# Final batch tile's MLP tower split across PSUM banks and overlapped in halves between TensorE and ScalarE

A Trainium2 kernel in raw Bass, reviewed for correctness before it was run.

## The reference

~~~python
import numpy as np
import jax
import jax.numpy as jnp
def _softmax(x, axis=-1):
    return jax.nn.softmax(x, axis=axis)
def _gelu(x):
    return jax.nn.gelu(x, approximate=True)
def _silu(x):
    return jax.nn.silu(x)
def _sigmoid(x):
    return jax.nn.sigmoid(x)
def _layernorm(x, axis=-1, eps=1e-05):
    m = jnp.mean(x, axis=axis, keepdims=True)
    v = jnp.var(x, axis=axis, keepdims=True)
    return (x - m) / jnp.sqrt(v + eps)
def _scatter_add(tgt, idx, src, axis=0):
    return tgt.at[idx].add(src)
def _segment_sum(src, seg, n):
    return jax.ops.segment_sum(src, seg, n)
kernel_name = 'mk_dlrm_tower_d1_rec_r8_adbe32'
def setup_inputs(seed: int=0):
    np.random.seed(seed)
    _w = jnp.asarray
    def _rec_inputs():
        import jax
        import jax.numpy as jnp
        _tk = jax.random.key(seed)
        dense_ctx = jax.random.normal(jax.random.fold_in(_tk, 190), (512, 16), jnp.float32)
        ids = jnp.stack([jax.random.randint(jax.random.fold_in(_tk, 200 + f), (512,), 0, v, jnp.int32) for f, v in enumerate([125000, 125000, 1250, 125000, 1250, 1250, 1000, 1250, 1000, 12500, 1250, 125000, 1000, 125000, 125000, 125000, 1000, 1000, 12500, 1000, 1250, 1000, 1000, 1000, 1000, 1000, 1250, 12500, 1250, 1000, 1000, 1250])], axis=1)
        tbl_0 = 0.05 * jax.random.normal(jax.random.fold_in(_tk, 500 + 0), (125000, 32), jnp.float32)
        tbl_1 = 0.05 * jax.random.normal(jax.random.fold_in(_tk, 500 + 1), (125000, 32), jnp.float32)
        tbl_2 = 0.05 * jax.random.normal(jax.random.fold_in(_tk, 500 + 2), (1250, 32), jnp.float32)
        tbl_3 = 0.05 * jax.random.normal(jax.random.fold_in(_tk, 500 + 3), (125000, 32), jnp.float32)
        tbl_4 = 0.05 * jax.random.normal(jax.random.fold_in(_tk, 500 + 4), (1250, 32), jnp.float32)
        tbl_5 = 0.05 * jax.random.normal(jax.random.fold_in(_tk, 500 + 5), (1250, 32), jnp.float32)
        tbl_6 = 0.05 * jax.random.normal(jax.random.fold_in(_tk, 500 + 6), (1000, 32), jnp.float32)
        tbl_7 = 0.05 * jax.random.normal(jax.random.fold_in(_tk, 500 + 7), (1250, 32), jnp.float32)
        tbl_8 = 0.05 * jax.random.normal(jax.random.fold_in(_tk, 500 + 8), (1000, 32), jnp.float32)
        tbl_9 = 0.05 * jax.random.normal(jax.random.fold_in(_tk, 500 + 9), (12500, 32), jnp.float32)
        tbl_10 = 0.05 * jax.random.normal(jax.random.fold_in(_tk, 500 + 10), (1250, 32), jnp.float32)
        tbl_11 = 0.05 * jax.random.normal(jax.random.fold_in(_tk, 500 + 11), (125000, 32), jnp.float32)
        tbl_12 = 0.05 * jax.random.normal(jax.random.fold_in(_tk, 500 + 12), (1000, 32), jnp.float32)
        tbl_13 = 0.05 * jax.random.normal(jax.random.fold_in(_tk, 500 + 13), (125000, 32), jnp.float32)
        tbl_14 = 0.05 * jax.random.normal(jax.random.fold_in(_tk, 500 + 14), (125000, 32), jnp.float32)
        tbl_15 = 0.05 * jax.random.normal(jax.random.fold_in(_tk, 500 + 15), (125000, 32), jnp.float32)
        tbl_16 = 0.05 * jax.random.normal(jax.random.fold_in(_tk, 500 + 16), (1000, 32), jnp.float32)
        tbl_17 = 0.05 * jax.random.normal(jax.random.fold_in(_tk, 500 + 17), (1000, 32), jnp.float32)
        tbl_18 = 0.05 * jax.random.normal(jax.random.fold_in(_tk, 500 + 18), (12500, 32), jnp.float32)
        tbl_19 = 0.05 * jax.random.normal(jax.random.fold_in(_tk, 500 + 19), (1000, 32), jnp.float32)
        tbl_20 = 0.05 * jax.random.normal(jax.random.fold_in(_tk, 500 + 20), (1250, 32), jnp.float32)
        tbl_21 = 0.05 * jax.random.normal(jax.random.fold_in(_tk, 500 + 21), (1000, 32), jnp.float32)
        tbl_22 = 0.05 * jax.random.normal(jax.random.fold_in(_tk, 500 + 22), (1000, 32), jnp.float32)
        tbl_23 = 0.05 * jax.random.normal(jax.random.fold_in(_tk, 500 + 23), (1000, 32), jnp.float32)
        tbl_24 = 0.05 * jax.random.normal(jax.random.fold_in(_tk, 500 + 24), (1000, 32), jnp.float32)
        tbl_25 = 0.05 * jax.random.normal(jax.random.fold_in(_tk, 500 + 25), (1000, 32), jnp.float32)
        tbl_26 = 0.05 * jax.random.normal(jax.random.fold_in(_tk, 500 + 26), (1250, 32), jnp.float32)
        tbl_27 = 0.05 * jax.random.normal(jax.random.fold_in(_tk, 500 + 27), (12500, 32), jnp.float32)
        tbl_28 = 0.05 * jax.random.normal(jax.random.fold_in(_tk, 500 + 28), (1250, 32), jnp.float32)
        tbl_29 = 0.05 * jax.random.normal(jax.random.fold_in(_tk, 500 + 29), (1000, 32), jnp.float32)
        tbl_30 = 0.05 * jax.random.normal(jax.random.fold_in(_tk, 500 + 30), (1000, 32), jnp.float32)
        tbl_31 = 0.05 * jax.random.normal(jax.random.fold_in(_tk, 500 + 31), (1250, 32), jnp.float32)
        _rk = jax.random.fold_in(_tk, 7)
        W_top1 = 0.0606339 * jax.random.normal(jax.random.fold_in(_tk, 801), (272, 512), jnp.float32)
        W_top2 = 0.0441942 * jax.random.normal(jax.random.fold_in(_tk, 802), (512, 256), jnp.float32)
        W_top3 = 0.0625 * jax.random.normal(jax.random.fold_in(_tk, 803), (256, 1), jnp.float32)
        b_top1 = jnp.zeros((512,), jnp.float32)
        b_top2 = jnp.zeros((256,), jnp.float32)
        return (dense_ctx, ids, tbl_0, tbl_1, tbl_2, tbl_3, tbl_4, tbl_5, tbl_6, tbl_7, tbl_8, tbl_9, tbl_10, tbl_11, tbl_12, tbl_13, tbl_14, tbl_15, tbl_16, tbl_17, tbl_18, tbl_19, tbl_20, tbl_21, tbl_22, tbl_23, tbl_24, tbl_25, tbl_26, tbl_27, tbl_28, tbl_29, tbl_30, tbl_31, W_top1, b_top1, W_top2, b_top2, W_top3)
    dense_ctx, ids, tbl_0, tbl_1, tbl_2, tbl_3, tbl_4, tbl_5, tbl_6, tbl_7, tbl_8, tbl_9, tbl_10, tbl_11, tbl_12, tbl_13, tbl_14, tbl_15, tbl_16, tbl_17, tbl_18, tbl_19, tbl_20, tbl_21, tbl_22, tbl_23, tbl_24, tbl_25, tbl_26, tbl_27, tbl_28, tbl_29, tbl_30, tbl_31, W_top1, b_top1, W_top2, b_top2, W_top3 = _rec_inputs()
    def _L0_rec_setup():
        import jax, jax.numpy as jnp
        import numpy as np
        B, N, K = (256, 32, 32)
        CIN_SIZE = [128, 128]
        key = jax.random.key(seed)
        k1, k2, k3 = jax.random.split(key, 3)
        inputs = jax.random.normal(k1, (B, N, K), dtype=jnp.float32)
        W0 = jax.random.normal(k2, (N * N, CIN_SIZE[0]), dtype=jnp.float32) * 0.04
        W1 = jax.random.normal(k3, (N * CIN_SIZE[0], CIN_SIZE[1]), dtype=jnp.float32) * 0.02
        return {'inputs': inputs, 'W0': W0, 'W1': W1}
    _L0_rec_all = _L0_rec_setup()
    _L0_rec_in = {k: v for k, v in _L0_rec_all.items() if k in ('W0', 'W1')}
    del _L0_rec_all
    return {'dense_ctx': dense_ctx, 'ids': ids, 'tbl_0': tbl_0, 'tbl_1': tbl_1, 'tbl_2': tbl_2, 'tbl_3': tbl_3, 'tbl_4': tbl_4, 'tbl_5': tbl_5, 'tbl_6': tbl_6, 'tbl_7': tbl_7, 'tbl_8': tbl_8, 'tbl_9': tbl_9, 'tbl_10': tbl_10, 'tbl_11': tbl_11, 'tbl_12': tbl_12, 'tbl_13': tbl_13, 'tbl_14': tbl_14, 'tbl_15': tbl_15, 'tbl_16': tbl_16, 'tbl_17': tbl_17, 'tbl_18': tbl_18, 'tbl_19': tbl_19, 'tbl_20': tbl_20, 'tbl_21': tbl_21, 'tbl_22': tbl_22, 'tbl_23': tbl_23, 'tbl_24': tbl_24, 'tbl_25': tbl_25, 'tbl_26': tbl_26, 'tbl_27': tbl_27, 'tbl_28': tbl_28, 'tbl_29': tbl_29, 'tbl_30': tbl_30, 'tbl_31': tbl_31, 'W_top1': W_top1, 'b_top1': b_top1, 'W_top2': W_top2, 'b_top2': b_top2, 'W_top3': W_top3, 'L0_rec_W0': _L0_rec_in['W0'], 'L0_rec_W1': _L0_rec_in['W1']}
def reference(dense_ctx, ids, tbl_0, tbl_1, tbl_2, tbl_3, tbl_4, tbl_5, tbl_6, tbl_7, tbl_8, tbl_9, tbl_10, tbl_11, tbl_12, tbl_13, tbl_14, tbl_15, tbl_16, tbl_17, tbl_18, tbl_19, tbl_20, tbl_21, tbl_22, tbl_23, tbl_24, tbl_25, tbl_26, tbl_27, tbl_28, tbl_29, tbl_30, tbl_31, W_top1, b_top1, W_top2, b_top2, W_top3, L0_rec_W0, L0_rec_W1):
    import jax
    import jax.numpy as jnp
    def _L0_rec_ref(inputs, W0, W1):
        import jax, jax.numpy as jnp
        import numpy as np
        B, N, K = (256, 32, 32)
        CIN_SIZE = [128, 128]
        b, n, k = inputs.shape
        x = inputs
        res = []
        for W in (W0, W1):
            prev = x.shape[1]
            z = jnp.einsum('bhd,bmd->bhmd', inputs, x).reshape(b, n * prev, k)
            x = jnp.einsum('bpd,pj->bjd', z, W)
            res.append(x)
        out = jnp.sum(jnp.concatenate(res, axis=1), axis=-1)
        return out
    e = jnp.stack([tbl_0[ids[:, 0]], tbl_1[ids[:, 1]], tbl_2[ids[:, 2]], tbl_3[ids[:, 3]], tbl_4[ids[:, 4]], tbl_5[ids[:, 5]], tbl_6[ids[:, 6]], tbl_7[ids[:, 7]], tbl_8[ids[:, 8]], tbl_9[ids[:, 9]], tbl_10[ids[:, 10]], tbl_11[ids[:, 11]], tbl_12[ids[:, 12]], tbl_13[ids[:, 13]], tbl_14[ids[:, 14]], tbl_15[ids[:, 15]], tbl_16[ids[:, 16]], tbl_17[ids[:, 17]], tbl_18[ids[:, 18]], tbl_19[ids[:, 19]], tbl_20[ids[:, 20]], tbl_21[ids[:, 21]], tbl_22[ids[:, 22]], tbl_23[ids[:, 23]], tbl_24[ids[:, 24]], tbl_25[ids[:, 25]], tbl_26[ids[:, 26]], tbl_27[ids[:, 27]], tbl_28[ids[:, 28]], tbl_29[ids[:, 29]], tbl_30[ids[:, 30]], tbl_31[ids[:, 31]]], axis=1)
    z = _L0_rec_ref(e, L0_rec_W0, L0_rec_W1)
    z = z.reshape(z.shape[0], -1)
    h = jnp.concatenate([z, dense_ctx], axis=1)
    h = jnp.maximum(h @ W_top1 + b_top1, 0.0)
    h = jnp.maximum(h @ W_top2 + b_top2, 0.0)
    y = h @ W_top3
    return y
_drawn_inputs = setup_inputs
def setup_inputs(seed=0):
    import zlib
    import numpy as np
    out = dict(_drawn_inputs(seed))
    spreads = {'b_top1': (0.0, 0.1), 'b_top2': (0.0, 0.1)}
    factors = {'tbl_0': 4.855,
     'tbl_1': 4.621,
     'tbl_2': 5.016,
     'tbl_3': 5.376,
     'tbl_4': 5.011,
     'tbl_5': 5.263,
     'tbl_6': 5.526,
     'tbl_7': 4.983,
     'tbl_8': 5.06,
     'tbl_9': 4.794,
     'tbl_10': 5.048,
     'tbl_11': 5.294,
     'tbl_12': 4.888,
     'tbl_13': 4.753,
     'tbl_14': 5.125,
     'tbl_15': 4.865,
     'tbl_16': 4.99,
     'tbl_17': 5.477,
     'tbl_18': 5.327,
     'tbl_19': 5.366,
     'tbl_20': 4.805,
     'tbl_21': 4.734,
     'tbl_22': 5.152,
     'tbl_23': 4.987,
     'tbl_24': 4.894,
     'tbl_25': 4.683,
     'tbl_26': 4.655,
     'tbl_27': 4.846,
     'tbl_28': 5.135,
     'tbl_29': 4.884,
     'tbl_30': 4.705,
     'tbl_31': 4.366,
     'L0_rec_W1': 8.0}
    for name, (base, spread) in spreads.items():
        noise = np.random.default_rng([zlib.crc32(name.encode()), seed]).standard_normal(out[name].shape)
        drawn = base * np.exp(spread * noise) if base else spread * noise
        out[name] = jnp.asarray(drawn.astype(out[name].dtype))
    for name, factor in factors.items():
        out[name] = (out[name] * factor).astype(out[name].dtype)
    return out
~~~

## The kernel before

This version passed the check below.

~~~python
from contextlib import ExitStack
import concourse.bass as bass
from concourse import mybir
FP32 = mybir.dt.float32
INT32 = mybir.dt.int32
ALU = mybir.AluOpType
ACT = mybir.ActivationFunctionType
P = 128
B, F, D = 512, 32, 32
J = 128
CTX = 16
N1, N2 = 512, 256
T = B // P
Q = P // D
G = P // Q
HALF = F // 2
F4 = F // 4
NEXT = F4 // 2
WRAP = F4 + NEXT
NEAR_PAIRS = 2 * F4 * (F4 - 1)
NEAR = NEAR_PAIRS + HALF
SQ = F4 * F4
FAR = 2 * SQ
PAIRS = NEAR + FAR
CROSS = HALF * HALF
LW = SQ + CROSS + HALF + SQ
WIDE = F + HALF
BANK = 512
QUAD = BANK // P
NQ = G // QUAD
SIDE = P // 2
QS = QUAD * Q // 2
PARTS = 0, 1, 2, 4, 6
NP = len(PARTS)
LEAD = 3
HPB = BANK // J
SQUARED = HALF * F // P
PACKED = F4 + SQUARED
M1, M2 = N1 // P, N2 // P
def build(nc, dense_ctx, ids, tables, w_top1, b_top1, w_top2, b_top2, w_top3, w0, w1, out):
    with ExitStack() as ctx:
        def sbuf(name, shape, dt=FP32):
            return ctx.enter_context(nc.sbuf_tensor(name, shape, dt))
        def sem(name):
            return ctx.enter_context(nc.semaphore(name))
        idx = sbuf("idx", [P, T, F], INT32)
        rows = sbuf("rows", [P, F * D])
        fields = sbuf("fields", [P, 4, WRAP, G])
        diag_blocks = sbuf("diag_blocks", [P, G, Q, F])
        pairs = sbuf("pairs", [P, G, PAIRS])
        squares = sbuf("squares", [P, G * WIDE])
        squares_v = squares[:, :].rearrange("p (g r) -> p g r", g=G)
        sums = sbuf("sums", [P, F * LW + F4 * P])
        at = F * P
        near = sums[:, 0:at].rearrange("p (h x) -> p h x", h=F)
        far = sums[:, at:at + HALF * P].rearrange("p (h x) -> p h x", h=HALF)
        at += HALF * P
        packed = sums[:, at:at + PACKED * P].rearrange("p (f x) -> p f x", f=PACKED)
        at += PACKED * P
        wide = sums[:, at:at + F * SIDE].rearrange("p (h x) -> p h x", h=F)
        w1_sb = sbuf("w1_sb", [P, F, J])
        w0_sb = sbuf("w0_sb", [P, F4, J])
        w0_rows = pairs[:, 0:5, :].rearrange("p g n -> p (g n)")[:, 0:F * F * J // P].rearrange(
            "p (k j) -> p k j", j=J)
        w0_t = squares[:, 0:F * F].rearrange("p (a c) -> p a c", a=F)
        w0_wrap = squares[:, F * F:F * F + F * WRAP].rearrange("p (u a c) -> p u a c", u=4, a=F4)
        w_near = sbuf("w_near", [P, NEAR])
        w_rest = sbuf("w_rest", [P, LW])
        v_near = sbuf("v_near", [P, F, J])
        v_far = sbuf("v_far", [P, HALF, J])
        v_square = sbuf("v_square", [P, SQUARED, J])
        moved_near = sbuf("moved_near", [P, F, NEAR])
        late = sbuf("late", [P, F4 * P])
        moved_far = [part.rearrange("p (h r) -> p h r", h=F4)
                     for part in (sums[:, F * LW:F * LW + F4 * P], late[:, :])]
        moved_square = sbuf("moved_square", [P, SQUARED, P])
        ident = sbuf("ident", [P, P])
        top1 = sbuf("top1", [P, 2, N1])
        top1_ctx = sbuf("top1_ctx", [CTX + 1, N1])
        top2 = sbuf("top2", [P, M1, N2])
        top3 = sbuf("top3", [P, M2])
        bias2 = sbuf("bias2", [P, M2])
        dense = sbuf("dense", [P, T, CTX])
        dense_t = sbuf("dense_t", [CTX + 1, T, P])
        inter = late[:, 0:2 * P].rearrange("p (k x) -> p k x", k=2)
        hid1 = late[:, 2 * P:(2 + M1) * P].rearrange("p (m x) -> p m x", m=M1)
        hid2 = late[:, (2 + M1) * P:(2 + M1 + M2) * P].rearrange("p (m x) -> p m x", m=M2)
        y_row = sbuf("y_row", [1, B])
        psum = ctx.enter_context(nc.psum_tensor("psum", [P, 8, BANK], FP32))
        near_bank, far_bank = ([psum[:, 2 * kind + n, :].rearrange("p (s x h) -> p h s x", s=2, h=F)
                                for n in range(2)] for kind in range(2))
        wide_bank = [psum[:, 4 + n, 0:BANK // 2].rearrange("p (x h) -> p h x", h=F) for n in range(2)]
        def by_side(columns, k):
            return columns.rearrange("p h (s x) -> p h s x", s=2)[:, :, :, k * QS:(k + 1) * QS]
        ps_x = psum[:, 6, 0:2 * P].rearrange("p (k x) -> p k x", k=2)
        ps_h1 = psum[:, 7, :].rearrange("p (m x) -> p m x", m=M1)
        ps_h2 = psum[:, 7, 0:M2 * P].rearrange("p (m x) -> p m x", m=M2)
        ps_y = psum[0:1, 7, M2 * P:(M2 + 1) * P]
        def view(flat, start, *dims):
            return bass.AP(flat.tensor, flat.offset + start, [flat.ap[0], *dims])
        def left_at(h, a, c):
            a, c = min(a, c), max(a, c)
            if a < HALF <= c:
                return h * LW + SQ + a * HALF + c - HALF
            if c < HALF:
                return h * LW + a * F4 + c - F4
            return h * LW + SQ + CROSS + HALF + (a - HALF) * F4 + c - HALF - F4
        def others(quarter):
            half = quarter // 2
            return ((4 * half + 1 - quarter) * F4, F4), ((1 - half) * HALF, HALF)
        def near_row(s, quarter, i):
            return (s - 1) * F + quarter * (F4 if s < NEXT else F4 // 2) + i
        ids_loaded = sem("ids_loaded")
        w0_loaded = [sem(f"w0_loaded{n}") for n in range(2)]
        w1_loaded = [sem(f"w1_loaded{n}") for n in range(4)]
        tower_loaded = sem("tower_loaded")
        ident_cleared = sem("ident_cleared")
        ident_ready = sem("ident_ready")
        blocks_cleared = sem("blocks_cleared")
        gathered = [sem(f"gathered{u}") for u in range(4)]
        rows_turned = sem("rows_turned")
        fields_wrapped = sem("fields_wrapped")
        products_ready = sem("products_ready")
        blocks_ready = sem("blocks_ready")
        w0_turned = sem("w0_turned")
        w0_t_saved = sem("w0_t_saved")
        w0_packed = sem("w0_packed")
        dense_loaded = sem("dense_loaded")
        ones_set = sem("ones_set")
        dense_turned = sem("dense_turned")
        dense_saved = sem("dense_saved")
        w_rest_ready = sem("w_rest_ready")
        w0_wrapped = sem("w0_wrapped")
        w_near_ready = sem("w_near_ready")
        near_cleared = sem("near_cleared")
        left_formed = sem("left_formed")
        left_saved = sem("left_saved")
        moved_far_ready = sem("moved_far_ready")
        own_far_added = sem("own_far_added")
        moved_near_ready = sem("moved_near_ready")
        squares_copied = sem("squares_copied")
        moved_square_ready = sem("moved_square_ready")
        v_formed = sem("v_formed")
        v_saved = sem("v_saved")
        v_turned = sem("v_turned")
        v_added = sem("v_added")
        v_square_turned = sem("v_square_turned")
        v_square_saved = sem("v_square_saved")
        quad_formed = sem("quad_formed")
        quad_saved_act = sem("quad_saved_act")
        quad_saved_dve = sem("quad_saved_dve")
        wide_packed = [sem("fields_packed"), sem("squares_packed")]
        last_fields_packed = sem("last_fields_packed")
        pairs_summed = sem("pairs_summed")
        x_summed = sem("x_summed")
        x_saved = sem("x_saved")
        h1_summed = sem("h1_summed")
        h1_ready = sem("h1_ready")
        h2_summed = sem("h2_summed")
        h2_ready = sem("h2_ready")
        y_summed = sem("y_summed")
        y_saved = sem("y_saved")
        y_stored = sem("y_stored")
        block = ctx.enter_context(nc.Block())
        NF, NN = HALF // HPB, F // HPB
        NEAR_BANKS, FAR_BANKS, SQUARE_BANK = (0, 1, 4, 5), (2, 3, 0, 1), 5
        PACKING = (0, F, F4, 0), (F, HALF, SQUARED, F4)
        PACKS = 16 * 2 * P // F, 16 * 2 * P // HALF
        w0_v = w0.rearrange("(r f c) j -> r c f j", r=Q, f=F4)
        EARLY = NN // 2
        def part_groups(n):
            return slice(PARTS[n] * QUAD, (PARTS[n + 1] if n + 1 < NP else NQ) * QUAD)
        def turned_bank(k):
            return 6 + k % 2 if k < EARLY else (0, 2, 4, 1)[k - EARLY]
        def pack(engine, kind, done):
            first, n, width, at = PACKING[kind]
            for r in range(P // n):
                for side in range(2):
                    start = side * SIDE + first
                    engine.dma_start(packed[r * n:(r + 1) * n, at:at + width, side * SIDE:(side + 1) * SIDE],
                                     wide[start:start + n, r * width:(r + 1) * width, :]
                                     ).then_inc(done, 16)
        @block.sync
        def _(sp):
            sp.dma_start(idx[:, :, :], ids.rearrange("p (t f) -> p t f", t=T)).then_inc(ids_loaded, 16)
            for n in range(2):
                part = slice(n * QUAD, (n + 1) * QUAD)
                sp.dma_start(w0_rows[:, part, :], w0.rearrange("(k p) j -> p k j", p=P)[:, part, :]
                             ).then_inc(w0_loaded[n], 16)
            sp.dma_start(dense[:, :, :], dense_ctx.rearrange("(t p) c -> p t c", p=P)).then_inc(dense_loaded, 16)
            w1_v = w1.rearrange("(h m) j -> m h j", m=J)
            for n in range(4):
                part = slice(n * F4, (n + 1) * F4)
                sp.dma_start(w1_sb[:, part, :], w1_v[:, part, :]).then_inc(w1_loaded[n], 16)
            for r in range(Q):
                sp.dma_start(w0_sb[r * F:(r + 1) * F, :, :], w0_v[r]).then_inc(w0_packed, 16)
            with nc.allow_non_contiguous_dma(reason="a few hundred biases"):
                for dst, src in (
                    (top1[:, :, :], w_top1[0:2 * J, :].rearrange("(k p) n -> p k n", p=P)),
                    (top1_ctx[0:CTX, :], w_top1[2 * J:2 * J + CTX, :]),
                    (top1_ctx[CTX:CTX + 1, :], b_top1.unsqueeze(0)),
                    (top2[:, :, :], w_top2.rearrange("(k p) n -> p k n", p=P)),
                    (top3[:, :], w_top3.rearrange("(k p) n -> p (k n)", p=P)),
                    (bias2[:, :], b_top2.rearrange("(k p) -> p k", p=P)),
                ):
                    sp.dma_start(dst, src).then_inc(tower_loaded, 16)
            with sp.Fori(0, T - 1) as t:
                sp.wait_ge(quad_saved_act, t * NQ + NQ)
                pack(sp, 0, wide_packed[0])
                pack(sp, 1, wide_packed[1])
            sp.wait_ge(quad_saved_act, T * NQ)
            pack(sp, 1, wide_packed[1])
            sp.wait_ge(y_saved, T)
            sp.dma_start(out.rearrange("b o -> o b"), y_row[:, :]).then_inc(y_stored, 16)
            sp.wait_ge(y_stored, 16)
        @block.gpsimd
        def _(pool):
            nc.gpsimd.memset(ident[:, :], 0.0).then_inc(ident_cleared, 1)
            pool.wait_ge(ident_cleared, 1)
            nc.gpsimd.affine_select(out=ident[:, :], in_=ident[:, :], compare_op=ALU.not_equal, fill=1.0,
                                    base=0, pattern=[[-1, P]], channel_multiplier=1).then_inc(ident_ready, 1)
            pool.wait_ge(ids_loaded, 16)
            for t in range(T):
                for f in range(F):
                    if t and f % F4 == 0:
                        pool.wait_ge(rows_turned, (t - 1) * 4 + f // F4 + 1)
                    pool.indirect_dma_start(rows[:, f * D:(f + 1) * D], None, tables[f],
                                            bass.IndirectOffsetOnAxis(idx[:, t, f:f + 1], 0)
                                            ).then_inc(gathered[f // F4], 16)
            pool.wait_ge(quad_saved_act, T * NQ)
            pack(pool, 0, last_fields_packed)
        @block.vector
        def _(dve):
            nc.vector.memset(dense_t[:, :, :], 1.0).then_inc(ones_set, 1)
            dve.wait_ge(w0_turned, 2)
            nc.vector.tensor_copy(squares[:, BANK:2 * BANK], psum[:, 1, :]).then_inc(w0_t_saved, 1)
            dve.wait_ge(w0_t_saved, 2)
            swapped = w0_t.rearrange("p a c -> p c a")
            for at, first, second in ((0, (0, F4), (F4, HALF)), (SQ, (0, HALF), (HALF, F)),
                                      (LW - SQ, (HALF, HALF + F4), (HALF + F4, F))):
                a, c = slice(*first), slice(*second)
                n = (a.stop - a.start) * (c.stop - c.start)
                nc.vector.tensor_tensor(w_rest[:, at:at + n].rearrange("p (a c) -> p a c", a=a.stop - a.start),
                                        w0_t[:, a, c], swapped[:, a, c], ALU.add)
            nc.vector.tensor_copy(w_rest[:, SQ + CROSS:SQ + CROSS + HALF],
                                  squares[:, HALF * (F + 1):F * F:F + 1]).then_inc(w_rest_ready, 1)
            nc.vector.tensor_copy(w_near[:, NEAR_PAIRS:NEAR], squares[:, 0:HALF * F:F + 1])
            quarter_step = (F4 * (F + 1), 4)
            for at, n in ((0, F4), (F4, NEXT)):
                last = nc.vector.tensor_tensor(
                    w0_wrap[:, :, :, at:at + n], view(squares[:, :], 0, quarter_step, (F, F4), (1, n)),
                    view(squares[:, :], 0, quarter_step, (1, F4), (F, n)), ALU.add)
            last.then_inc(w0_wrapped, 1)
            dve.wait_ge(w0_wrapped, 1)
            for s in range(1, NEXT + 1):
                n = F4 if s < NEXT else F4 // 2
                start = near_row(s, 0, 0)
                last = nc.vector.tensor_copy(
                    w_near[:, start:start + 4 * n].rearrange("p (u i) -> p u i", u=4),
                    view(squares[:, :], F * F + s, (F4 * WRAP, 4), (WRAP + 1, n)))
            last.then_inc(w_near_ready, 1)
            nc.vector.memset(moved_near[:, :, :], 0.0).then_inc(near_cleared, 1)
            nc.vector.memset(diag_blocks[:, :, :, :], 0.0).then_inc(blocks_cleared, 1)
            left = sums[:, 0:F * LW]
            def left_view(h, a, c, steps):
                here = left_at(h, a, c)
                return view(left, here, *((left_at(h + x, a + y, c + z) - here, n) for (x, y, z), n in steps))
            def form_moved_far(half):
                i, j, c = half * HALF, half * HALF + F4, (1 - half) * HALF
                for n in range(2):
                    dst = moved_far[n][:, :, half * SQ:(half + 1) * SQ].rearrange("p h (i j) -> p h i j", i=F4)
                    last = nc.vector.tensor_tensor(
                        dst,
                        left_view(i, j, c + n * F4, (((0, 0, 1), F4), ((1, 0, 0), F4), ((0, 1, 0), F4))),
                        left_view(j, i, c + n * F4, (((0, 0, 1), F4), ((0, 1, 0), F4), ((1, 0, 0), F4))), ALU.add)
                last.then_inc(moved_far_ready, 1)
            def add_own_far(half):
                dve.wait_ge(moved_far_ready, half + 1)
                i, h = half * HALF, (1 - half) * HALF
                for n in range(2):
                    cols = moved_far[n][:, :, half * SQ:(half + 1) * SQ]
                    last = nc.vector.tensor_tensor(
                        cols, cols, left_view(h + n * F4, i, i + F4, (((1, 0, 0), F4), ((0, 0, 1), SQ))), ALU.add)
                last.then_inc(own_far_added, 1)
            def form_moved_near(quarter):
                for s in range(1, NEXT + 1):
                    runs = ((0, s, F4 - s), (F4 - s, 0, s)) if s < NEXT else ((0, s, s),)
                    for i, j, n in runs:
                        row = near_row(s, quarter, i)
                        i, j = i + quarter * F4, j + quarter * F4
                        for c, nc_ in others(quarter):
                            last = nc.vector.tensor_tensor(
                                moved_near[:, c:c + nc_, row:row + n],
                                left_view(i, j, c, (((0, 0, 1), nc_), ((1, 1, 0), n) if n > 1 else ((0, 0, 0), 1))),
                                left_view(j, i, c, (((0, 0, 1), nc_), ((1, 1, 0), n) if n > 1 else ((0, 0, 0), 1))),
                                ALU.add)
                return last
            def form_moved_near_squares():
                for quarter in range(2):
                    row, i = NEAR_PAIRS + quarter * F4, quarter * F4
                    for c, n in others(quarter):
                        last = nc.vector.tensor_copy(moved_near[:, c:c + n, row:row + F4],
                                                     left_view(i, i, c, (((0, 0, 1), n), ((1, 1, 0), F4))))
                return last
            def turn_rows(t, u):
                dve.wait_ge(gathered[u], (t + 1) * (16 * F4))
                nc.vector.transpose(fields[:, u, 0:F4, :].rearrange("p f g -> p (f g)"),
                                    rows[:, u * F4 * D:(u + 1) * F4 * D]).then_inc(rows_turned, 1)
                dve.wait_ge(rows_turned, t * 4 + u + 1)
                nc.vector.tensor_copy(fields[:, u, F4:WRAP, :], fields[:, u, 0:NEXT, :]).then_inc(fields_wrapped, 1)
            def form_far(gs, half):
                by_group = fields[:, :, :, gs].rearrange("p u f g -> p g u f")
                start = NEAR + half * SQ
                shape = [P, gs.stop - gs.start, F4, F4]
                return nc.vector.tensor_tensor(
                    pairs[:, gs, start:start + SQ].rearrange("p g (i j) -> p g i j", i=F4),
                    by_group[:, :, 2 * half, 0:F4].unsqueeze(3).to_broadcast(shape),
                    by_group[:, :, 2 * half + 1, 0:F4].unsqueeze(2).to_broadcast(shape), ALU.mult)
            def form_first_far():
                for n in range(2):
                    form_far(slice(n * G // 2, (n + 1) * G // 2), 0)
            turn_rows(0, 0)
            turn_rows(0, 1)
            dve.wait_ge(near_cleared, 1)
            dve.wait_ge(left_saved, F // 4)
            form_moved_far(0)
            for quarter in range(2):
                form_moved_near(quarter)
            last = form_moved_near_squares()
            last.then_inc(moved_near_ready, 1)
            dve.wait_ge(left_saved, F // 2 * 3 // 4)
            form_moved_near(2)
            form_first_far()
            turn_rows(0, 2)
            dve.wait_ge(left_saved, F // 2)
            form_moved_far(1)
            add_own_far(0)
            add_own_far(1)
            form_moved_near(3).then_inc(moved_near_ready, 1)
            dve.wait_ge(squares_copied, 1)
            for quarter in (2, 3):
                for h, n in others(quarter):
                    cols = moved_square[:, :, h // SQUARED * HALF:(h + n) // SQUARED * HALF].rearrange(
                        "p f (r i) -> p r f i", i=HALF)[:, :, :, (quarter - 2) * F4:(quarter - 1) * F4]
                    i = quarter * F4
                    last = nc.vector.tensor_tensor(
                        cols, cols, left_view(i, i, h, (((0, 0, SQUARED), n // SQUARED), ((0, 0, 1), SQUARED),
                                                        ((1, 1, 0), F4))), ALU.add)
            last.then_inc(moved_square_ready, 1)
            def add_moved(k):
                dve.wait_ge(v_saved, k + 1)
                dve.wait_ge(v_turned, k + 1)
                v = v_near[:, k * HPB:(k + 1) * HPB, :].rearrange("p h j -> p (h j)")
                nc.vector.tensor_tensor(v, v, psum[:, turned_bank(k), :], ALU.add).then_inc(v_added, 1)
            def form_products(n):
                gs = part_groups(n)
                by_group = fields[:, :, :, gs].rearrange("p u f g -> p g u f")
                for s in range(1, NEXT + 1):
                    size = F4 if s < NEXT else F4 // 2
                    start = near_row(s, 0, 0)
                    nc.vector.tensor_tensor(
                        pairs[:, gs, start:start + 4 * size].rearrange("p g (u i) -> p g u i", u=4),
                        by_group[:, :, :, 0:size], by_group[:, :, :, s:s + size], ALU.mult)
                form_far(gs, 1).then_inc(products_ready, 1)
            def save_quad(t, k):
                dve.wait_ge(quad_formed, t * NQ + k + 1)
                for half in range(2):
                    own = slice(half * SQ, (half + 1) * SQ)
                    last = nc.vector.tensor_copy(by_side(far[own], k),
                                                 far_bank[k % 2][own, (1 - half) * HALF:(2 - half) * HALF])
                last.then_inc(quad_saved_dve, 1)
            turn_rows(0, 3)
            dve.wait_ge(fields_wrapped, 4)
            for n in range(LEAD):
                form_products(n)
            dve.wait_ge(moved_square_ready, 1)
            for k in range(NQ):
                save_quad(0, k)
                if LEAD + k < NP:
                    form_products(LEAD + k)
                if 2 <= k < 2 + EARLY:
                    add_moved(k - 2)
            for n in range(EARLY, NN):
                add_moved(n)
            with dve.Fori(1, T) as t:
                turn_rows(t, 0)
                turn_rows(t, 1)
                form_first_far()
                turn_rows(t, 2)
                turn_rows(t, 3)
                dve.wait_ge(fields_wrapped, (t + 1) * 4)
                for n in range(NP - 1):
                    form_products(n)
                dve.wait_ge(pairs_summed, t)
                for k in range(NQ):
                    save_quad(t, k)
                    if k == 0:
                        form_products(NP - 1)
        @block.scalar
        def _(act):
            def form_near_squares(t):
                act.wait_ge(rows_turned, t * 4 + 2)
                nc.scalar.activation(pairs[:, :, NEAR_PAIRS:NEAR].rearrange("p g (u f) -> p g u f", f=F4),
                                     fields[:, 0:2, 0:F4, :].rearrange("p u f g -> p g u f"), ACT.Square)
            def form_blocks(t, n):
                gs = part_groups(n)
                if n == 0:
                    act.wait_ge(rows_turned, (t + 1) * 4)
                for dst, quarters, fn in ((squares_v[:, gs, F:WIDE], slice(2, 4), ACT.Square),
                                          (squares_v[:, gs, 0:F], slice(0, 4), ACT.Copy)):
                    nc.scalar.activation(dst.rearrange("p g (u f) -> p g u f", f=F4),
                                         fields[:, quarters, 0:F4, gs].rearrange("p u f g -> p g u f"), fn)
                for q in range(Q):
                    own = slice(q * D, (q + 1) * D)
                    last = nc.scalar.copy(diag_blocks[own, gs, q, :].rearrange("p g (u f) -> p g u f", u=4),
                                          fields[own, :, 0:F4, gs].rearrange("p u f g -> p g u f"))
                last.then_inc(blocks_ready, 1)
            act.wait_ge(w0_turned, 1)
            nc.scalar.copy(squares[:, 0:BANK], psum[:, 0, :]).then_inc(w0_t_saved, 1)
            act.wait_ge(dense_turned, 1)
            act.wait_ge(ones_set, 1)
            nc.scalar.copy(dense_t[0:CTX, :, :].rearrange("p t x -> p (t x)"), psum[0:CTX, 7, :]
                           ).then_inc(dense_saved, 1)
            for k in range(F // 2):
                act.wait_ge(left_formed, k + 1)
                b = 2 + 2 * (k % 3)
                nc.scalar.copy(sums[:, 2 * k * LW:2 * (k + 1) * LW].rearrange("p (h w) -> p h w", h=2),
                               psum[:, b:b + 2, 0:LW]).then_inc(left_saved, 1)
                if k == F // 4:
                    form_near_squares(0)
            act.wait_ge(w_near_ready, 1)
            act.wait_ge(left_saved, F // 2)
            last = nc.scalar.copy(moved_square[:, :, :].rearrange("p f (r i) -> p r f i", i=HALF),
                                  view(sums[:, :], SQ + CROSS, (SQUARED * LW, F // SQUARED), (LW, SQUARED),
                                       (1, HALF)))
            last.then_inc(squares_copied, 1)
            for k in range(NN):
                act.wait_ge(v_formed, k + 1)
                nc.scalar.copy(v_near[:, k * HPB:(k + 1) * HPB, :].rearrange("p h j -> p (h j)"),
                               psum[:, NEAR_BANKS[k % 4], :]).then_inc(v_saved, 1)
            def save_quad(t, k):
                act.wait_ge(quad_formed, t * NQ + k + 1)
                nc.scalar.copy(by_side(near, k), near_bank[k % 2])
                for side in range(2):
                    own = slice(side * SIDE, side * SIDE + WIDE)
                    last = nc.scalar.copy(wide[own, :, k * QS:(k + 1) * QS], wide_bank[k % 2][own])
                last.then_inc(quad_saved_act, 1)
            def tower_step(k, t):
                if k == 0:
                    act.wait_ge(h1_summed, t + 1)
                    nc.scalar.activation(hid1, ps_h1, ACT.Relu).then_inc(h1_ready, 1)
                if k == 1:
                    act.wait_ge(h2_summed, t + 1)
                    for m in range(M2):
                        last = nc.scalar.activation(hid2[:, m, :], ps_h2[:, m, :], ACT.Relu,
                                                    bias=bias2[:, m:m + 1])
                    last.then_inc(h2_ready, 1)
                if k == 2:
                    act.wait_ge(y_summed, t + 1)
                    nc.scalar.copy(y_row[:, bass.ds(t * P, P)], ps_y).then_inc(y_saved, 1)
            def save_x(t):
                act.wait_ge(x_summed, t + 1)
                nc.scalar.copy(inter[:, :, :], ps_x).then_inc(x_saved, 1)
            for k in range(NF):
                act.wait_ge(v_formed, NN + k + 1)
                nc.scalar.copy(v_far[:, k * HPB:(k + 1) * HPB, :].rearrange("p h j -> p (h j)"),
                               psum[:, FAR_BANKS[k], :]).then_inc(v_saved, 1)
            act.wait_ge(blocks_cleared, 1)
            for n in range(LEAD):
                form_blocks(0, n)
            act.wait_ge(moved_square_ready, 1)
            for k in range(NQ):
                save_quad(0, k)
                if LEAD + k < NP:
                    form_blocks(0, LEAD + k)
            act.wait_ge(v_square_turned, 1)
            nc.scalar.copy(v_square[:, :, :].rearrange("p h j -> p (h j)"), psum[:, SQUARE_BANK, :]
                           ).then_inc(v_square_saved, 1)
            form_near_squares(1)
            for n in range(NP - 1):
                form_blocks(1, n)
            act.wait_ge(tower_loaded, 16 * 6)
            def save_quads(t):
                act.wait_ge(pairs_summed, t)
                for kind in range(2):
                    act.wait_ge(wide_packed[kind], t * PACKS[kind])
                for k in range(NQ):
                    save_quad(t, k)
                    if k == 0:
                        form_blocks(t, NP - 1)
                    if k == 1:
                        save_x(t - 1)
            with act.Fori(1, T - 1) as t:
                save_quads(t)
                tower_step(0, t - 1)
                form_near_squares(t + 1)
                form_blocks(t + 1, 0)
                form_blocks(t + 1, 1)
                tower_step(1, t - 1)
                for n in range(2, NP - 1):
                    form_blocks(t + 1, n)
                tower_step(2, t - 1)
            save_quads(T - 1)
            for k in range(3):
                tower_step(k, T - 2)
            save_x(T - 1)
            for k in range(3):
                tower_step(k, T - 1)
        @block.tensor
        def _(pe):
            def mm(*args, **kw):
                return nc.tensor.matmul(*args, **kw)
            pe.wait_ge(ident_ready, 1)
            for n in range(2):
                pe.wait_ge(w0_loaded[n], 16)
                for k in range(QUAD):
                    last = nc.tensor.transpose(psum[:, n, k * P:(k + 1) * P], w0_rows[:, n * QUAD + k, :],
                                               ident[:, :])
                last.then_inc(w0_turned, 1)
            pe.wait_ge(dense_loaded, 16)
            for t in range(T):
                last = nc.tensor.transpose(psum[0:CTX, 7, t * P:(t + 1) * P], dense[:, t, :], ident[:, :])
            last.then_inc(dense_turned, 1)
            pe.wait_ge(w_rest_ready, 1)
            for k in range(F // 2):
                if 2 * k % F4 == 0:
                    pe.wait_ge(w1_loaded[2 * k // F4], 16)
                if k >= 3:
                    pe.wait_ge(left_saved, k - 2)
                if k == 2:
                    pe.wait_ge(dense_saved, 1)
                for n in range(2):
                    last = mm(psum[:, 2 + 2 * (k % 3) + n, 0:LW], w1_sb[:, 2 * k + n, :],
                              w_rest[:, :], start=True, stop=True)
                last.then_inc(left_formed, 1)
            pe.wait_ge(w_near_ready, 1)
            for k in range(NN):
                if k == 2:
                    pe.wait_ge(left_saved, F // 2 - 2)
                if k >= 4:
                    pe.wait_ge(v_saved, k - 3)
                mm(psum[:, NEAR_BANKS[k % 4], :], w_near[:, :], w1_sb[:, k * HPB:(k + 1) * HPB, :],
                   start=True, stop=True).then_inc(v_formed, 1)
            pe.wait_ge(left_saved, F // 2)
            def turn_near(k):
                if 2 <= k < EARLY:
                    pe.wait_ge(v_added, k - 1)
                for n in range(HPB):
                    last = nc.tensor.transpose(psum[:, turned_bank(k), n * J:(n + 1) * J],
                                               moved_near[:, k * HPB + n, :], ident[:, :])
                last.then_inc(v_turned, 1)
            def turn_far(k):
                if k == 0:
                    pe.wait_ge(own_far_added, 2)
                if FAR_BANKS[k] in NEAR_BANKS:
                    pe.wait_ge(v_saved, NN)
                for n in range(HPB):
                    h = k * HPB + n
                    last = nc.tensor.transpose(psum[:, FAR_BANKS[k], n * J:(n + 1) * J],
                                               moved_far[h // F4][:, h % F4, :], ident[:, :])
                last.then_inc(v_formed, 1)
            def turn_squares():
                pe.wait_ge(moved_square_ready, 1)
                for f in range(SQUARED):
                    last = nc.tensor.transpose(psum[:, SQUARE_BANK, f * J:(f + 1) * J], moved_square[:, f, :],
                                               ident[:, :])
                last.then_inc(v_square_turned, 1)
            def form_quad(t, k, first=False):
                if k in PARTS:
                    pe.wait_ge(blocks_ready, t * NP + PARTS.index(k) + 1)
                    pe.wait_ge(products_ready, t * NP + PARTS.index(k) + 1)
                if not first:
                    pe.wait_ge(quad_saved_act, t * NQ + k - 1)
                    pe.wait_ge(quad_saved_dve, t * NQ + k - 1)
                blocks = diag_blocks[:, k * QUAD:(k + 1) * QUAD, :, :].rearrange("p g q h -> p g (q h)")
                def form_pair_sums():
                    for n in range(QUAD):
                        g, columns = k * QUAD + n, slice(n * P, (n + 1) * P)
                        mm(psum[:, k % 2, columns], pairs[:, g, 0:NEAR], blocks[:, n, :], start=True, stop=True)
                        last = mm(psum[:, 2 + k % 2, columns], pairs[:, g, NEAR:PAIRS], blocks[:, n, :],
                                  start=True, stop=True)
                    return last
                def form_wide_sums():
                    for n in range(QUAD // 2):
                        for side in range(2):
                            g = side * QUAD // 2 + n
                            last = mm(psum[side * SIDE:side * SIDE + WIDE, 4 + k % 2, n * P:(n + 1) * P],
                                      squares_v[:, k * QUAD + g, :], blocks[:, g, :], start=True, stop=True)
                    return last
                if k % 2 == 0:
                    form_pair_sums()
                    form_wide_sums().then_inc(quad_formed, 1)
                else:
                    form_wide_sums()
                    form_pair_sums().then_inc(quad_formed, 1)
            def form_x1(t, last):
                if last:
                    pe.wait_ge(last_fields_packed, PACKS[0])
                else:
                    pe.wait_ge(wide_packed[0], (t + 1) * PACKS[0])
                for f in range(F4):
                    mm(ps_x[:, 0, :], w0_sb[:, f, :], packed[:, f, :], start=False, stop=f == F4 - 1,
                       skip_group_check=True)
            def contract(t, behind=(), first=False, last=False):
                behind = dict(enumerate(behind))
                if 0 in behind:
                    behind[0]()
                if first:
                    pe.wait_ge(quad_saved_act, NQ - 1)
                    pe.wait_ge(quad_saved_dve, NQ - 1)
                    turn_near(EARLY)
                    turn_near(EARLY + 1)
                    turn_near(EARLY + 2)
                pe.wait_ge(quad_saved_act, (t + 1) * NQ)
                pe.wait_ge(quad_saved_dve, (t + 1) * NQ)
                if first:
                    pe.wait_ge(w0_packed, 16 * Q)
                    turn_near(EARLY + 3)
                    turn_squares()
                for h in range(F):
                    if first and h % HPB == 0:
                        pe.wait_ge(v_added, h // HPB + 1)
                    mm(ps_x[:, 1, :], v_near[:, h, :], near[:, h, :], start=h == 0, stop=False)
                if 1 in behind:
                    behind[1]()
                for h in range(HALF):
                    far_part = mm(ps_x[:, 1, :], v_far[:, h, :], far[:, h, :], start=False, stop=False)
                far_part.then_inc(pairs_summed, 1)
                if 2 in behind:
                    behind[2]()
                form_x1(t, last)
                if first:
                    pe.wait_ge(v_square_saved, 1)
            def finish_x2(t):
                pe.wait_ge(wide_packed[1], (t + 1) * PACKS[1])
                for f in range(SQUARED):
                    final = mm(ps_x[:, 1, :], v_square[:, f, :], packed[:, F4 + f, :], start=False,
                               stop=f == SQUARED - 1)
                final.then_inc(x_summed, 1)
            def tower_step(k, t):
                if k == 0:
                    for m in range(M1):
                        mm(ps_h1[:, m, :], top1_ctx[:, m * P:(m + 1) * P], dense_t[:, bass.ds(t, 1), :],
                           start=m == 0, stop=False, skip_group_check=True)
                    pe.wait_ge(x_saved, t + 1)
                    for m in range(M1):
                        for i in range(2):
                            last = mm(ps_h1[:, m, :], top1[:, i, m * P:(m + 1) * P], inter[:, i, :],
                                      start=False, stop=i == 1, skip_group_check=True)
                    last.then_inc(h1_summed, 1)
                if k == 1:
                    pe.wait_ge(h1_ready, t + 1)
                    for m in range(M2):
                        for i in range(M1):
                            last = mm(ps_h2[:, m, :], top2[:, i, m * P:(m + 1) * P], hid1[:, i, :],
                                      start=i == 0, stop=i == M1 - 1)
                    last.then_inc(h2_summed, 1)
                if k == 2:
                    pe.wait_ge(h2_ready, t + 1)
                    for i in range(M2):
                        last = mm(ps_y, top3[:, i:i + 1], hid2[:, i, :], start=i == 0, stop=i == M2 - 1)
                    last.then_inc(y_summed, 1)
            pe.wait_ge(tower_loaded, 16 * 6)
            for k in range(NF):
                turn_far(k)
            pe.wait_ge(moved_near_ready, 2)
            turn_near(0)
            turn_near(1)
            pe.wait_ge(v_saved, NN + NF)
            for k in range(NQ):
                form_quad(0, k, first=k < 2)
                if 2 <= k - 1 < EARLY:
                    turn_near(k - 1)
            contract(0, first=True)
            def form_quads(t):
                for k in range(NQ):
                    form_quad(t, k)
                    if k == 1:
                        finish_x2(t - 1)
            with pe.Fori(1, T - 1) as t:
                form_quads(t)
                contract(t, [lambda k=k: tower_step(k, t - 1) for k in range(3)])
            form_quads(T - 1)
            contract(T - 1, [lambda k=k: tower_step(k, T - 2) for k in range(3)], last=True)
            finish_x2(T - 1)
            pe.wait_ge(y_saved, T - 1)
            for k in range(3):
                tower_step(k, T - 1)
def kernel(**inputs):
    import numpy as np
    import concourse.bacc as bacc
    from concourse.bass_utils import run_bass_kernel_spmd
    nc = bacc.Bacc("TRN2", target_bir_lowering=False, num_devices=1)
    arrays = {}
    def dram(name):
        a = np.ascontiguousarray(inputs[name])
        arrays["in_" + name] = a
        return nc.dram_tensor("in_" + name, a.shape, mybir.dt.from_np(a.dtype), kind="ExternalInput").ap()
    ids = inputs["ids"].reshape(T, 2, NQ, QUAD // 2, Q, F).transpose(4, 2, 1, 3, 0, 5).reshape(P, T * F)
    inputs = {**inputs, "ids": ids}
    tables = [dram(f"tbl_{f}") for f in range(F)]
    args = {name: dram(name) for name in ("dense_ctx", "ids", "W_top1", "b_top1", "W_top2", "b_top2", "W_top3",
                                          "L0_rec_W0", "L0_rec_W1")}
    out = nc.dram_tensor("out", (B, 1), FP32, kind="ExternalOutput").ap()
    build(nc, args["dense_ctx"], args["ids"], tables, args["W_top1"], args["b_top1"], args["W_top2"],
          args["b_top2"], args["W_top3"], args["L0_rec_W0"], args["L0_rec_W1"], out)
    result = run_bass_kernel_spmd(nc, [arrays], core_ids=[0])
    return result.results[0]["out"]
~~~

## The change

After the last batch tile nothing else is left to hide the three tower layers, so TensorE and ScalarE take turns waiting on each other. The change gives that last tower its own code, using PSUM banks 0 to 3 (free once the last quads are saved) beside bank 7. Layer one is summed and rectified in two halves in banks 7 and 0. Layer two runs with its contraction index outermost so that it can start on the first half, with its two outputs in banks 1 and 2. Layer three goes to bank 3 and consumes each half of `hid2` as it arrives.

~~~diff
--- before.py
+++ after.py
@@ -95,8 +95,11 @@
         ps_x = psum[:, 6, 0:2 * P].rearrange("p (k x) -> p k x", k=2)
         ps_h1 = psum[:, 7, :].rearrange("p (m x) -> p m x", m=M1)
         ps_h2 = psum[:, 7, 0:M2 * P].rearrange("p (m x) -> p m x", m=M2)
         ps_y = psum[0:1, 7, M2 * P:(M2 + 1) * P]
+        last_h1 = [psum[:, bank, m * P:(m + 1) * P] for bank in (7, 0) for m in range(M1 // 2)]
+        last_h2 = [psum[:, 1 + m, 0:P] for m in range(M2)]
+        last_y = psum[0:1, 3, 0:P]
         def view(flat, start, *dims):
             return bass.AP(flat.tensor, flat.offset + start, [flat.ap[0], *dims])
         def left_at(h, a, c):
             a, c = min(a, c), max(a, c)
@@ -503,10 +506,20 @@
             save_quads(T - 1)
             for k in range(3):
                 tower_step(k, T - 2)
             save_x(T - 1)
-            for k in range(3):
-                tower_step(k, T - 1)
+            for half in range(2):
+                act.wait_ge(h1_summed, T + half)
+                m = half * M1 // 2
+                nc.scalar.activation(hid1[:, m:m + M1 // 2, :],
+                                     psum[:, (7, 0)[half], 0:M1 // 2 * P].rearrange("p (m x) -> p m x", x=P),
+                                     ACT.Relu).then_inc(h1_ready, 1)
+            for m in range(M2):
+                act.wait_ge(h2_summed, T + m)
+                nc.scalar.activation(hid2[:, m, :], last_h2[m], ACT.Relu, bias=bias2[:, m:m + 1]
+                                     ).then_inc(h2_ready, 1)
+            act.wait_ge(y_summed, T)
+            nc.scalar.copy(y_row[:, (T - 1) * P:T * P], last_y).then_inc(y_saved, 1)
         @block.tensor
         def _(pe):
             def mm(*args, **kw):
                 return nc.tensor.matmul(*args, **kw)
@@ -683,10 +696,30 @@
             form_quads(T - 1)
             contract(T - 1, [lambda k=k: tower_step(k, T - 2) for k in range(3)], last=True)
             finish_x2(T - 1)
             pe.wait_ge(y_saved, T - 1)
-            for k in range(3):
-                tower_step(k, T - 1)
+            for m in range(M1):
+                mm(last_h1[m], top1_ctx[:, m * P:(m + 1) * P], dense_t[:, T - 1, :],
+                   start=m % (M1 // 2) == 0, stop=False, skip_group_check=True)
+            pe.wait_ge(x_saved, T)
+            for m in range(M1):
+                for i in range(2):
+                    last = mm(last_h1[m], top1[:, i, m * P:(m + 1) * P], inter[:, i, :],
+                              start=False, stop=i == 1, skip_group_check=True)
+                if (m + 1) % (M1 // 2) == 0:
+                    last.then_inc(h1_summed, 1)
+            for i in range(M1):
+                if i % (M1 // 2) == 0:
+                    pe.wait_ge(h1_ready, T + i // (M1 // 2))
+                for m in range(M2):
+                    last = mm(last_h2[m], top2[:, i, m * P:(m + 1) * P], hid1[:, i, :],
+                              start=i == 0, stop=i == M1 - 1)
+                    if i == M1 - 1:
+                        last.then_inc(h2_summed, 1)
+            for i in range(M2):
+                pe.wait_ge(h2_ready, T + i)
+                last = mm(last_y, top3[:, i:i + 1], hid2[:, i, :], start=i == 0, stop=i == M2 - 1)
+            last.then_inc(y_summed, 1)
 def kernel(**inputs):
     import numpy as np
     import concourse.bacc as bacc
     from concourse.bass_utils import run_bass_kernel_spmd
~~~

## The check

The check is the build for the chip, then a run in the instruction-level simulator with its race detector on. The run must end, and the outputs must be finite and agree with the reference within bounds. The ways it can end:

A. it passes
B. a data race: two accesses to the same memory (SBUF, PSUM or DRAM) that nothing orders, a PSUM bank conflict among them
C. a semaphore race: a wait that different increments can meet, or an increment or clear that is not ordered with a wait and can change what the wait sees
D. deadlock or hang: instructions wait on each other for ever, whether the build finds the cycle, the simulator stops, or the run times out
E. NaN or inf turns up in an output or on the way
F. wrong values: finite, but they differ from the reference by more than the check allows
G. a read of memory that was never written or still holds another tile's data, or an access out of bounds
H. the build refuses the kernel: no space, an operand or instruction that the hardware rules do not allow, or a check of the builder such as low-precision accumulation
I. the chip stops the program with an error

## The review, before the run

**PSUM reuse, the main risk.** The tail writes banks 7, 0, 1, 2 and 3.
- Banks 0 and 1 were last read by ScalarE (`near_bank`), and banks 2 and 3 by VectorE (`far_bank`).
- `contract(T - 1, ...)` executes `pe.wait_ge(quad_saved_act, (t + 1) * NQ)` and the same for `quad_saved_dve`, both to 32. These are the full totals, so every quad copy is done. Nothing later on TensorE writes banks 0 to 3 before the tail: the `v_near` and `v_far` matmuls, `form_x1` and `finish_x2` use bank 6, and the T-2 tower uses bank 7.
- Bank 7 was last read by the copy of `ps_y` for T-2. The retained `pe.wait_ge(y_saved, T - 1)` covers it.

**Bank conflicts in the overlap.**
- ScalarE reads bank 7 after `h1_summed` reaches T, while TensorE is in bank 0.
- ScalarE reads bank 0 while TensorE writes banks 1 and 2.
- ScalarE reads bank 1 after the first `h2_summed` increment, while TensorE finishes bank 2.
- ScalarE reads bank 2 while TensorE starts bank 3.
- `save_x(T - 1)` reads bank 6 while the context matmuls write banks 7 and 0.

No bank is shared at any of these moments.

**Written bits.** The Trainium skill's PSUM page says a starting matmul clears the bits of its whole bank over the quadrants it writes.
- `start=m % (M1 // 2) == 0` is true for m=0 (bank 7) and m=2 (bank 0), one start per bank, issued first. Then m=1 and m=3 find clear bits and overwrite.
- The six-column-block pattern is the old `ps_h1` idiom cut in two. The later `top1` matmuls all use `start=False` and add.
- `last_h2[0]` and `last_h2[1]` are open together, but in banks 1 and 2, so the second start cannot clear the first group's bits. Had both stayed in bank 7, the interleaved order would have lost a partial sum on a chip.
- `last_y` has bank 3 to itself.

**Semaphore counts.** With T=4, each of the five tower semaphores stands at 3 after the T-2 tower.
- `h1_summed`: increments at m=1 and m=3 give 4 and 5. ScalarE waits for `T + half`, which is 4 and 5.
- `h1_ready`: two activations give 4 and 5. TensorE waits for 4 at i=0 and 5 at i=2.
- `h2_summed`: increments at i=3 for m=0 and m=1 give 4 and 5. The waits `T + m` match.
- `h2_ready`: 4 and 5, against `T + i`.
- `y_summed`: one increment to 4, against T. `y_saved` reaches 4, which is what SP awaits.

Each semaphore has a single incrementing engine working in order, so an early second increment cannot satisfy a wait wrongly.

**Deadlock.** `x_saved` reaching T needs `save_x(T - 1)`. That needs the T-2 tower, already issued inside `contract`, and `x_summed` at 4 from `finish_x2(T - 1)`, issued before the tail. After that the handoffs alternate forward with no cycle.

**SBUF reuse.**
- `hid1` is rewritten after ScalarE has waited for `h2_summed` at T-1, so the T-2 readers are done. `hid2` is covered likewise by `y_summed`.
- ScalarE writes `hid1[:, 2:4, :]` while TensorE reads `hid1[:, 0:2, :]`. The ranges are disjoint columns of `late`: 512 to 768 against 256 to 512. `hid2` rows are disjoint too.

**Shapes and indices.**
- `last_h1` lists bank 7 blocks 0 and 1, then bank 0 blocks 0 and 1. `m = half * M1 // 2` gives 0 and 2, so blocks reach the matching `hid1` rows.
- The activation input is [128, 256] viewed as [128, 2, 128], equal to its output.
- `dense_t[:, T - 1, :]` is [17, 128]. `last_y` and the `y_row` slice are both [1, 128].
- All PSUM traffic is fp32.

**Numerics.** Each output still sums the same terms in the same order. Only placement and the interleave across outputs differ.

**Least trusted place.** The interleaved, unskipped groups of `last_h2` deserve the least trust, with the reuse of bank 0 next. The separate banks and the two quad waits close both.

Chances: A 95%, B 1.5%, C 0.5%, D 0.5%, E 0.3%, F 1%, G 0.2%, H 0.8%, I 0.2%.

Forecast: A.

## The result

The version passed the check.

## Which parts matter

Each of these was run through the same check:

- the change without its part at lines 507 to 508 (from `for k in range(3):`) of the kernel before: deadlocked ("DeadlockException: Deadlock detected! / simulate(): machine quiescent with 32 timeline(s) still parked — deadlock: /   core 0 I-1183: parked on SemWait { wait: SyncWait { sync_type: semaphore, id: 154, ant_name: Some("h2_summed"), wait_mode: sem_ge_imm, wait_value: Some(4), wait_reg: None }, receive_overhead_ns: 8 }")
- the change without its part at lines 687 to 688 (from `for k in range(3):`) of the kernel before: deadlocked ("DeadlockException: Deadlock detected! / simulate(): machine quiescent with 17 timeline(s) still parked — deadlock: /   core 0 I-1183: parked on SemWait { wait: SyncWait { sync_type: semaphore, id: 152, ant_name: Some("h1_summed"), wait_mode: sem_ge_imm, wait_value: Some(5), wait_reg: None }, receive_overhead_ns: 8 }")

## Why

The pass rests on two things: PSUM placement that keeps the engines and the open sums apart, and semaphore counts that agree on both engines. The runs with a part left out test only the second.

**Counts.** T is 4, so `h1_summed`, `h1_ready`, `h2_summed`, `h2_ready` and `y_summed` all stand at 3 after the T-2 tower. The new tail raises each of the first four twice, to 5, and `y_summed` once, to 4. The waits are `T + half`, `T + i // (M1 // 2)`, `T + m`, `T + i` and `T`: 4 and 5 for the first four, then 4.

With the old ScalarE loop kept, its tail raises `h1_ready` once, to 4, and then waits at `act.wait_ge(h2_summed, t + 1)` for 4. On TensorE the first increment of `h2_summed` comes after `pe.wait_ge(h1_ready, T + i // (M1 // 2))`, which at i=2 asks for 5. No instruction makes that fifth increment, so TensorE never reaches the `h2_summed` increment. The tool shows the wait on `h2_summed` for 4; TensorE's side is read from the code.

With the old TensorE loop kept, `h1_summed` rises once for the last tile, to 4. ScalarE's first half passes and raises `h1_ready` to 4. Its second half waits for 5, the wait the tool names. TensorE goes through `h1_ready` at 4 and stops at `h2_ready` for 4, whose increments stand later in ScalarE's code than its stuck wait.

**Reuse of banks 0 to 3.** Before the last contraction TensorE waits for `quad_saved_act` and `quad_saved_dve` at `(t + 1) * NQ`, which is 32. That is every quad copy of the kernel, so no reader of these banks is left. Bank 7 is freed by `pe.wait_ge(y_saved, T - 1)`. Dropping that wait would leave the T-2 copy of `ps_y` unordered with the new sums in bank 7 (not run).

**One start per bank in layer one.** `start=m % (M1 // 2) == 0` starts m=0 in bank 7 and m=2 in bank 0. The second block of each bank finds clear bits and overwrites.
- With `start=m == 0`, as in `ps_h1`, no start would be issued in bank 0, and m=2 and m=3 would rest on the bits the last quad there left. By the code its fourth start (`columns` 384 to 512) leaves columns 0 to 256 clear, so they would overwrite, but by that accident alone (not run).
- With a start on every m, the start of m=1 would clear m=0's bits, and m=0's first `top1` matmul would overwrite its context and bias term (not run).

**Two open groups in layer two.** With i outermost, both outputs stay open together. `last_h2` puts them in banks 1 and 2, so neither start clears the other's bits. In one bank, the first output would lose its i=0 term on a chip (not run).

**Overlap.** ScalarE reads 7, 0, 1 and 2 in turn, while TensorE has moved on to 0, then 1 and 2, then 2, then 3. Had all of layer one stayed in bank 7, the first Relu could read that bank while TensorE wrote m=2 and m=3 there (not run).

**SBUF.** The second Relu writes columns 512 to 768 of `late` while layer two may read 256 to 512. The `hid2` halves are disjoint as well.

The evidence does not settle whether the tail is faster, how wide the margin of the comparison is, or what each bank choice alone would do when changed.

## On a chip

The PSUM page of the Trainium skill says that two engines in one bank and quadrant at once raise an error and can corrupt data. By the code, every handoff in the tail moves ScalarE to a bank that TensorE has left, so no collision is expected. No chip run is shown, so neither this nor any gain in time is confirmed on hardware.

## The review in hindsight

The forecast was right. The deciding steps were the count table, with each tower semaphore at 3 and then the increments matched to the waits at 4 and 5, and the check of start flags bank by bank. The two runs with a part left out bear out the counts: the stuck waits, `h2_summed` for 4 and `h1_summed` for 5, are what that table gives when one engine keeps its old loop.

One real flaw is "The six-column-block pattern is the old `ps_h1` idiom cut in two". `ps_h1` has M1 = 4 blocks, and the cut leaves two per bank. Nothing in the conclusion depends on the slip.

"After that the handoffs alternate forward with no cycle" was asserted rather than walked through. The counts listed just before it support it, but a walk through the tail would have shown how each engine relies on the other's second increment.

## What to carry to other kernels

When a handoff between two engines is split into halves, change the increments and the waits on both sides together and count them from the value the loops leave behind; each run that kept one engine's old loop deadlocked. When a loop order is turned so that several accumulation groups are open at once, give each group its own bank, or start only the first matmul issued in each bank and quadrant, with `skip_group_check=True` as in this kernel's layer one, keep the columns disjoint, and check that no other engine reads that bank while a group in it is still being written. The PSUM page of the Trainium skill says a start clears the written bits of the whole bank over the quadrants it writes, and that no error is raised when this spoils another sum.
